# Pacing of the late edge-table scatters on the GpSimd queue in the layer-0 edge phase

A Trainium2 kernel in raw Bass, reviewed for correctness before it was run.

## The reference

~~~python
import numpy as np
import jax
import jax.numpy as jnp
def _softmax(x, axis=-1):
    return jax.nn.softmax(x, axis=axis)
def _gelu(x):
    return jax.nn.gelu(x, approximate=True)
def _silu(x):
    return jax.nn.silu(x)
def _sigmoid(x):
    return jax.nn.sigmoid(x)
def _layernorm(x, axis=-1, eps=1e-05):
    m = jnp.mean(x, axis=axis, keepdims=True)
    v = jnp.var(x, axis=axis, keepdims=True)
    return (x - m) / jnp.sqrt(v + eps)
def _scatter_add(tgt, idx, src, axis=0):
    return tgt.at[idx].add(src)
def _segment_sum(src, seg, n):
    return jax.ops.segment_sum(src, seg, n)
kernel_name = 'mk_gnn_preln_d4_gnn_r16_098c9e'
def setup_inputs(seed: int=0):
    np.random.seed(seed)
    _w = jnp.asarray
    def _rec_inputs():
        import jax
        import jax.numpy as jnp
        _gk = jax.random.key(seed)
        x = -0.000202 + 1 * jax.random.normal(jax.random.fold_in(_gk, 1), (3125, 256), jnp.float32)
        _s = jax.random.randint(jax.random.fold_in(_gk, 2), (50000,), 0, 3125, jnp.int32)
        _d = jax.random.randint(jax.random.fold_in(_gk, 3), (50000,), 0, 3125, jnp.int32)
        _loop = jnp.arange(3125, dtype=jnp.int32)
        src = jnp.concatenate([_s, _d, _loop])
        dst = jnp.concatenate([_d, _s, _loop])
        _o = jnp.argsort(dst, stable=True)
        src = src[_o]
        dst = dst[_o]
        edge_weight = jax.random.uniform(jax.random.fold_in(_gk, 14), (103125,), jnp.float32, 0.0, 0.999999)
        return (x, src, dst, edge_weight)
    x, src, dst, edge_weight = _rec_inputs()
    def _L0_gnn_setup():
        import jax, jax.numpy as jnp
        import numpy as np
        N_NODES = 25000
        N_EDGES = 25000
        D = 256
        key = jax.random.key(seed)
        k1, k2, k3, k4, k5 = jax.random.split(key, 5)
        feat = jax.random.normal(k1, (N_NODES, D), dtype=jnp.float32)
        src = jax.random.randint(k2, (N_EDGES,), 0, N_NODES, dtype=jnp.int32)
        dst = jax.random.randint(k3, (N_EDGES,), 0, N_NODES, dtype=jnp.int32)
        a = float(np.sqrt(6.0 / (D + D)))
        W1 = jax.random.uniform(k4, (D, D), minval=-a, maxval=a, dtype=jnp.float32)
        W2 = jax.random.uniform(k5, (D, D), minval=-a, maxval=a, dtype=jnp.float32)
        b = jnp.zeros((D,), dtype=jnp.float32)
        return {'feat': feat, 'W1': W1, 'W2': W2, 'b': b, 'src': src, 'dst': dst}
    _L0_gnn_all = _L0_gnn_setup()
    _L0_gnn_in = {k: v for k, v in _L0_gnn_all.items() if k in ('W1', 'W2', 'b')}
    del _L0_gnn_all
    def _L1_gnn_setup():
        import jax, jax.numpy as jnp
        import numpy as np
        N_NODES = 6250
        N_EDGES = 100000
        D = 256
        key = jax.random.key(seed)
        ks = jax.random.split(key, 8)
        h6_all = jax.random.normal(ks[0], (N_NODES, D), dtype=jnp.float32)
        edge_index = jax.random.randint(ks[1], (2, N_EDGES), 0, N_NODES, dtype=jnp.int64)
        edge_weight = jax.random.uniform(ks[2], (N_EDGES,), dtype=jnp.float32)
        s = 1.0 / np.sqrt(D)
        W = jax.random.normal(ks[3], (D, D), dtype=jnp.float32) * s
        b = jnp.zeros((D,), dtype=jnp.float32)
        W1 = jax.random.normal(ks[4], (D, D), dtype=jnp.float32) * s
        b1 = jnp.zeros((D,), dtype=jnp.float32)
        W2 = jax.random.normal(ks[5], (D, D), dtype=jnp.float32) * s
        b2 = jnp.zeros((D,), dtype=jnp.float32)
        return {'h6_all': h6_all, 'edge_index': edge_index, 'edge_weight': edge_weight, 'W': W, 'b': b, 'W1': W1, 'b1': b1, 'W2': W2, 'b2': b2}
    _L1_gnn_all = _L1_gnn_setup()
    _L1_gnn_in = {k: v for k, v in _L1_gnn_all.items() if k in ('W', 'b', 'W1', 'b1', 'W2', 'b2')}
    del _L1_gnn_all
    def _L2_gnn_setup():
        import jax, jax.numpy as jnp
        import numpy as np
        V = 6250
        E = 18750
        D = 256
        BN_EPS = 1e-05
        key = jax.random.key(seed)
        ks = jax.random.split(key, 8)
        features = jax.random.normal(ks[0], (V, D), dtype=jnp.float32)
        edges = jax.random.randint(ks[1], (E, 2), 0, V, dtype=jnp.int64)
        s = 1.0 / np.sqrt(D)
        W0 = jax.random.normal(ks[2], (D, D), dtype=jnp.float32) * s
        b0 = jax.random.normal(ks[3], (D,), dtype=jnp.float32) * s
        W1 = jax.random.normal(ks[4], (D, D), dtype=jnp.float32) * s
        b1 = jax.random.normal(ks[5], (D,), dtype=jnp.float32) * s
        gamma = jnp.ones((D,), dtype=jnp.float32)
        beta = jnp.zeros((D,), dtype=jnp.float32)
        return {'features': features, 'edges': edges, 'W0': W0, 'b0': b0, 'W1': W1, 'b1': b1, 'gamma': gamma, 'beta': beta}
    _L2_gnn_all = _L2_gnn_setup()
    _L2_gnn_in = {k: v for k, v in _L2_gnn_all.items() if k in ('W0', 'b0', 'W1', 'b1', 'gamma', 'beta')}
    del _L2_gnn_all
    def _L3_gnn_setup():
        import jax, jax.numpy as jnp
        import numpy as np
        ALPHA = 0.2
        N_NODES = 3125
        N_EDGES = 50000
        IN_DIM = 256
        HEADS = 4
        OUT_DIM = 64
        key = jax.random.key(seed)
        k1, k2, k3, k4, k5, k6 = jax.random.split(key, 6)
        feat = jax.random.normal(k1, (N_NODES, IN_DIM), dtype=jnp.float32)
        src = jax.random.randint(k2, (N_EDGES,), 0, N_NODES, dtype=jnp.int32)
        dst = jax.random.randint(k3, (N_EDGES,), 0, N_NODES, dtype=jnp.int32)
        W = jax.random.normal(k4, (HEADS * OUT_DIM, IN_DIM), dtype=jnp.float32) * 0.05
        attn_l = jax.random.normal(k5, (HEADS, OUT_DIM), dtype=jnp.float32)
        attn_r = jax.random.normal(k6, (HEADS, OUT_DIM), dtype=jnp.float32)
        return {'feat': feat, 'src': src, 'dst': dst, 'W': W, 'attn_l': attn_l, 'attn_r': attn_r}
    _L3_gnn_all = _L3_gnn_setup()
    _L3_gnn_in = {k: v for k, v in _L3_gnn_all.items() if k in ('W', 'attn_l', 'attn_r')}
    del _L3_gnn_all
    return {'x': x, 'src': src, 'dst': dst, 'edge_weight': edge_weight, 'L0_gnn_W1': _L0_gnn_in['W1'], 'L0_gnn_W2': _L0_gnn_in['W2'], 'L0_gnn_b': _L0_gnn_in['b'], 'L1_gnn_W': _L1_gnn_in['W'], 'L1_gnn_b': _L1_gnn_in['b'], 'L1_gnn_W1': _L1_gnn_in['W1'], 'L1_gnn_b1': _L1_gnn_in['b1'], 'L1_gnn_W2': _L1_gnn_in['W2'], 'L1_gnn_b2': _L1_gnn_in['b2'], 'L2_gnn_W0': _L2_gnn_in['W0'], 'L2_gnn_b0': _L2_gnn_in['b0'], 'L2_gnn_W1': _L2_gnn_in['W1'], 'L2_gnn_b1': _L2_gnn_in['b1'], 'L2_gnn_gamma': _L2_gnn_in['gamma'], 'L2_gnn_beta': _L2_gnn_in['beta'], 'L3_gnn_W': _L3_gnn_in['W'], 'L3_gnn_attn_l': _L3_gnn_in['attn_l'], 'L3_gnn_attn_r': _L3_gnn_in['attn_r']}
def reference(x, src, dst, edge_weight, L0_gnn_W1, L0_gnn_W2, L0_gnn_b, L1_gnn_W, L1_gnn_b, L1_gnn_W1, L1_gnn_b1, L1_gnn_W2, L1_gnn_b2, L2_gnn_W0, L2_gnn_b0, L2_gnn_W1, L2_gnn_b1, L2_gnn_gamma, L2_gnn_beta, L3_gnn_W, L3_gnn_attn_l, L3_gnn_attn_r):
    import jax
    import jax.numpy as jnp
    def _L0_gnn_ref(feat, W1, W2, b, src, dst):
        import jax, jax.numpy as jnp
        import numpy as np
        N_NODES = 25000
        N_EDGES = 25000
        D = 256
        n = feat.shape[0]
        ones = jnp.ones(src.shape[0], dtype=feat.dtype)
        out_deg = jnp.maximum(jax.ops.segment_sum(ones, src, num_segments=n), 1.0)
        in_cnt = jax.ops.segment_sum(ones, dst, num_segments=n)
        t1 = feat @ W1
        msg = t1[src] + feat[src] * feat[dst] @ W2
        scale = jnp.sqrt(out_deg[src]) * jnp.sqrt(out_deg[dst])
        msg = msg / scale[:, None]
        agg = jax.ops.segment_sum(msg, dst, num_segments=n)
        embed = jnp.where(in_cnt[:, None] > 0, t1 + agg, jnp.zeros_like(t1))
        embed = embed + b
        embed = jax.nn.leaky_relu(embed, negative_slope=0.01)
        norm = jnp.linalg.norm(embed, axis=1, keepdims=True)
        embed = embed / jnp.maximum(norm, 1e-12)
        return embed
    def _L1_gnn_ref(h6_all, edge_index, edge_weight, W, b, W1, b1, W2, b2):
        import jax, jax.numpy as jnp
        import numpy as np
        N_NODES = 6250
        N_EDGES = 100000
        D = 256
        N = h6_all.shape[0]
        row, col = (edge_index[0], edge_index[1])
        sl = jnp.arange(N, dtype=edge_index.dtype)
        row_sl = jnp.concatenate([row, sl])
        col_sl = jnp.concatenate([col, sl])
        ew_sl = jnp.concatenate([edge_weight, jnp.ones((N,), dtype=edge_weight.dtype)])
        deg = jax.ops.segment_sum(ew_sl, row_sl, num_segments=N)
        dinv = jnp.where(deg > 0, jax.lax.rsqrt(deg), 0.0)
        norm = dinv[row_sl] * ew_sl * dinv[col_sl]
        xw = h6_all @ W
        msgs = xw[col_sl] * norm[:, None]
        h7 = jax.ops.segment_sum(msgs, row_sl, num_segments=N) + b
        h = jax.nn.relu(h7 @ W1 + b1)
        out = h @ W2 + b2
        return out
    def _L2_gnn_ref(features, edges, W0, b0, W1, b1, gamma, beta):
        import jax, jax.numpy as jnp
        import numpy as np
        V = 6250
        E = 18750
        D = 256
        BN_EPS = 1e-05
        num_verts = features.shape[0]
        h_self = jnp.einsum('vd,od->vo', features, W0) + b0
        h_nbr = jnp.einsum('vd,od->vo', features, W1) + b1
        src = jnp.concatenate([edges[:, 0], edges[:, 1]])
        dst = jnp.concatenate([edges[:, 1], edges[:, 0]])
        agg = jax.ops.segment_sum(h_nbr[src], dst, num_segments=num_verts)
        y = h_self + agg
        mean = jnp.mean(y, axis=0)
        var = jnp.var(y, axis=0)
        y_hat = (y - mean) * jax.lax.rsqrt(var + BN_EPS) * gamma + beta
        return jax.nn.relu(y_hat)
    def _L3_gnn_ref(feat, src, dst, W, attn_l, attn_r):
        import jax, jax.numpy as jnp
        import numpy as np
        ALPHA = 0.2
        N_NODES = 3125
        N_EDGES = 50000
        IN_DIM = 256
        HEADS = 4
        OUT_DIM = 64
        n = feat.shape[0]
        ft = (feat @ W.T).reshape(n, HEADS, OUT_DIM)
        a1 = jnp.einsum('nhd,hd->nh', ft, attn_l)
        a2 = jnp.einsum('nhd,hd->nh', ft, attn_r)
        e = jax.nn.leaky_relu(a1[src] + a2[dst], negative_slope=ALPHA)
        m = jax.ops.segment_max(e, dst, num_segments=n)
        ex = jnp.exp(e - m[dst])
        s = jax.ops.segment_sum(ex, dst, num_segments=n)
        a = ex / s[dst]
        msg = ft[src] * a[:, :, None]
        out = jax.ops.segment_sum(msg, dst, num_segments=n)
        out = out.reshape(n, HEADS * OUT_DIM)
        return jax.nn.elu(out)
    edge_index = jnp.stack([src, dst])
    edge_index_t = jnp.stack([src, dst], axis=1)
    h = jnp.maximum(_layernorm(x, axis=-1), 0.0)
    x = x + _L0_gnn_ref(h, L0_gnn_W1, L0_gnn_W2, L0_gnn_b, src, dst)
    h = jnp.maximum(_layernorm(x, axis=-1), 0.0)
    x = x + _L1_gnn_ref(h, edge_index, edge_weight, L1_gnn_W, L1_gnn_b, L1_gnn_W1, L1_gnn_b1, L1_gnn_W2, L1_gnn_b2)
    h = jnp.maximum(_layernorm(x, axis=-1), 0.0)
    x = x + _L2_gnn_ref(h, edge_index_t, L2_gnn_W0, L2_gnn_b0, L2_gnn_W1, L2_gnn_b1, L2_gnn_gamma, L2_gnn_beta)
    h = jnp.maximum(_layernorm(x, axis=-1), 0.0)
    x = x + _L3_gnn_ref(h, src, dst, L3_gnn_W, L3_gnn_attn_l, L3_gnn_attn_r)
    return x
_drawn_inputs = setup_inputs
def setup_inputs(seed=0):
    import zlib
    import numpy as np
    out = dict(_drawn_inputs(seed))
    spreads = {'L0_gnn_b': (0.0, 0.8),
     'L1_gnn_b': (0.0, 0.1),
     'L1_gnn_b1': (0.0, 0.1),
     'L1_gnn_b2': (0.0, 0.1),
     'L2_gnn_gamma': (1.0, 0.2),
     'L2_gnn_beta': (0.0, 0.1)}
    factors = {'L0_gnn_W2': 2.954, 'L2_gnn_b0': 8.0}
    for name, (base, spread) in spreads.items():
        noise = np.random.default_rng([zlib.crc32(name.encode()), seed]).standard_normal(out[name].shape)
        drawn = base * np.exp(spread * noise) if base else spread * noise
        out[name] = jnp.asarray(drawn.astype(out[name].dtype))
    for name, factor in factors.items():
        out[name] = (out[name] * factor).astype(out[name].dtype)
    return out
~~~

## The kernel before

This version passed the check below.

Parts that the change does not touch are left out, as marked.

~~~python
import concourse.bass as bass
from concourse import mybir
import math
from contextlib import ExitStack
F32 = mybir.dt.float32
I32 = mybir.dt.int32
BF16 = mybir.dt.bfloat16
F32R = mybir.dt.float32r
ALU = mybir.AluOpType
ACT = mybir.ActivationFunctionType
AX = mybir.AxisListType
P = 128
N = 3125
D = 256
NT = -(-N // P)
NP = NT * P
E = 103125
EC = -(-E // P)
EP = EC * P
SH = 64
WS = 3 * SH
SB = 8
G = 26
NG = EC // G
GS = 16
GR = 2
NGS = -(-EC // GS)
QB = -(-EC // P)
CALM = 304
assert NG * G == EC and P % GS == 0 and SH % SB == 0
LONG = 8
CELLS = NP * NP
TAIL = 24
KF = EP + EC
MANY = 256
OUT_OF_TABLE = float(2 ** 24)
LN_EPS = 1e-5
H = 4
HD = D // H
FW = HD + 1
def skewed(eng, n, main, late=None, begun=False):
    late = late or (lambda k, s, r: None)
    if not begun:
        main(0, 0, 0)
    with eng.Fori(0, (n - 1) // 2) as i:
        main(2 * i + 1, 1, i)
        late(2 * i, 0, i)
        main(2 * i + 2, 0, i + 1)
        late(2 * i + 1, 1, i)
    if n % 2 == 0:
        main(n - 1, 1, n // 2 - 1)
        late(n - 2, 0, n // 2 - 1)
        late(n - 1, 1, n // 2 - 1)
    else:
        late(n - 1, 0, n // 2)
def overlapped(eng, step):
    assert NT % 2
    m = NT // 2
    step((0, 0, 0), None)
    with eng.Fori(0, m - 1) as i:
        step((2 * i + 1, 1, i), (2 * i, 0))
        step((2 * i + 2, 0, i + 1), (2 * i + 1, 1))
    step((NT - 2, 1, m - 1), (NT - 3, 0))
    step((NT - 1, 0, m), (NT - 2, 1), last=True)
    step(None, (NT - 1, 0))
class Chain:
    def __init__(self, eng, sem):
        self.eng, self.sem, self.n, self.rounds = eng, sem, 0, 0
    def do(self, ins):
        self.n += 1
        ins.then_inc(self.sem, 1)
    def after(self):
        self.eng.wait_ge(self.sem, self.rounds + self.n)
    def run(self, n, per, tile):
        start = self.n
        def counted(k, s, r):
            self.n, self.rounds = start, k * per
            tile(k, s, r)
            assert self.n - start == per, self.n - start
        skewed(self.eng, n, counted)
        self.n, self.rounds = start + n * per, 0
class Shared:
    pass
def build(nc, x_in, src, dst, ew, iota, dstg, vecs, cols, w0, w1, w2, w3, out):
    ctx = ExitStack()
    sems = {}
    def sem(name):
        if name not in sems:
            sems[name] = ctx.enter_context(nc.semaphore(name))
        return sems[name]
    with ctx:
        def sb(name, shape, dt=F32, c=ctx):
            return c.enter_context(nc.sbuf_tensor(name, shape, dt))
        table = nc.dram_tensor("table", [CELLS, 2], F32)
        keyflat = nc.dram_tensor("keyflat", [KF + 2 * EP + TAIL * EC], F32)
        counts = nc.dram_tensor("counts", [NT, P, NT, P], F32)
        counts_b = nc.dram_tensor("counts_b", [NT, P, NT, P], BF16)
        counts_t = nc.dram_tensor("counts_t", [NT, P, NT, P], BF16)
        x1 = nc.dram_tensor("x_kept", [P, NT, D], F32)
        psum = ctx.enter_context(nc.psum_tensor("psum", [P, 8, 512], F32))
# ... lines 101 to 142 left out
def phase_edges_and_l0(nc, sem, sb, a):
# ... lines 144 to 149 left out
    with ctx:
        def buf(name, shape, dt=F32):
            return sb(name, shape, dt, ctx)
        def pieces(flat, *shapes):
            at, got = 0, []
            for dt, *shape in shapes:
                n = -(-math.prod(shape) * (2 if dt == BF16 else 4) // 4)
                assert at + n <= flat.shape[-1], (at, n, flat.shape)
                t = flat[:, at:at + n]
                t = t if dt == F32 else t.bitcast(dt)
                names = "abcd"[:len(shape)]
                got.append(t.rearrange(f"p ({' '.join(names)}) -> p {' '.join(names)}", **dict(zip(names, shape))))
                at += n
            return got
        tk = buf("tk", [P, 2, NT, P, 2])
        zero = tk[:, 1, :, :, :].rearrange("p j d c -> p (j d c)")
        region = buf("region", [P, 3, NP])
        cs = region[:, 0, :].rearrange("p (j d) -> p j d", j=NT)
        half = lambda n: region[:, 1, n * NP // 2:(n + 1) * NP // 2].bitcast(BF16).rearrange("p (j s) -> p j s", j=NT)
        ct, cb = half(0), half(1)
        wt = region[:, 2, :].rearrange("p (j s) -> p j s", j=NT)
        srci, dsti, dst1, dst64, dst512, key, fl, sent, red = pieces(
            region[:, :, :].rearrange("p a n -> p (a n)"), (I32, EC), (I32, EC), (I32, EC), (I32, EC), (I32, EC),
            (F32, EC), (F32, 3, EC), (F32, EC), (F32, 3, P))
        t0, t1, f0 = fl[:, 0, :].bitcast(I32), fl[:, 1, :].bitcast(I32), fl[:, 2, :]
        eq, wF, win, ewin, kb, ewb = pieces(
            acc[:, :, :].rearrange("p t d -> p (t d)"), (BF16, 2, 2, SB * P), (F32, 2, SB * P), (F32, 2, 2, WS),
            (F32, 2, WS), (F32, 2, P), (F32, 2, P))
        io2, hlo, lob, hib = pieces(hx[:, :, :].rearrange("p t d -> p (t d)"), (BF16, P, G), (BF16, 2, P, G),
                                    (BF16, EC), (BF16, EC))
        wl1, hhi, wsp, dstg = pieces(tk[:, 0, :, :, :].rearrange("p j d c -> p (j d c)"), (F32, 4, D),
                                     (BF16, 2, 4, NT * G), (BF16, 3, EC), (I32, GS * P // GR))
        hhi = hhi.rearrange("p s a (n c) -> p s a n c", n=NT)
        ewt = buf("ewt", [P, EC])
        col = buf("l1col", [P, 10])
        bc = buf("bc", [P, 2, D])
        idxT = buf("idxT", [P, EC], I32)
        valT = buf("valT", [P, EC, 2])
        io = buf("io", [P, P])
        identb = buf("identb", [P, P], BF16)
        zbb = buf("zbb", [P, 512], BF16)
        st = buf("st", [P, 6])
        sti = buf("sti", [1, 1], I32)
        gmm = buf("gmm", [GR * NGS, 2])
        ends, endi = buf("ends", [1, 2, NGS]), buf("endi", [1, 2, NGS], I32)
        within = buf("within", [1, 2, NT, NGS], BF16)
        needf, need = buf("needf", [1, NT]), buf("need", [1, NT], I32)
        clr = buf("clr", [1, NGS], I32)
        gm = buf("gm", [P, NT])
        wl0 = buf("wl0", [P, 4, D])
        hk = buf("hk", [P, D])
        q = buf("q", [P, D])
        ab = buf("ab", [P, 2, D])
        abT = buf("abT", [P, 4, P])
        e1 = buf("e1", [P, D])
        e2 = buf("e2", [P, D])
        sq = buf("sq", [P, D])
        msk = buf("msk", [P, 1])
        nrm = buf("nrm", [P, 4])
        od2 = buf("od2", [P, 2, NT])
        od3 = buf("od3", [P, 2, NT])
        g1 = buf("g1", [P, D])
        rest = buf("rest", [P, 2 * P])
        st1, mv1 = buf("st1", [P, 6]), buf("mv1", [P, 2])
        ln1 = buf("ln1", [P, 4])
        pF, pB, pW = psum[:, 0, :], psum[:, 1, :], psum[:, 2, :]
        pt = psum[:, 3, 0:3 * P].rearrange("p (n e) -> p n e", n=3)
        kbp, ewp = psum[:, 4:6, 0:P], psum[:, 4:6, P:P + WS]
        ph = psum[:, 6, 0:4 * NT]
        pg = psum[:, 7, :]
        pq = psum[:, 0, 0:D + 1]
        pab, pe = psum[:, 1, :], psum[:, 1, 0:D]
        pC = psum[:, 2:5, :]
        pL = psum[:, 5:8, :]
        pwz, pbz = psum[:, 4, :], psum[:, 5, 0:2]
        columns = lambda c: min(P, EC - c * P)
        def blocks_of(eng):
            eng.wait_ge(sem("shift"), 1)
            return eng.value_load(sti[0:1, 0:1], min_val=1, max_val=EP // SH + 1)
        block = ctx.enter_context(nc.Block())
        @block.sync
        def _(eng):
            rows = lambda t: t.rearrange("(p c) -> p c", p=P)
            for t, s in ((srci, a.src[0:EP]), (dsti, a.dst[0:EP])):
                eng.dma_start(t, rows(s)).then_inc(sem("ld"), 16)
            for t, s in ((dst1, a.dst[1:EP + 1]), (dst64, a.dst[SH:SH + EP]), (dst512, a.dst[LONG * SH:LONG * SH + EP])):
                eng.dma_start(t, rows(s)).then_inc(sem("ldr"), 16)
            eng.dma_start(ewt[:, :], rows(a.ew[0:EP])).then_inc(sem("ldm"), 16)
            eng.dma_start(dstg[0:GR * NGS, :], a.dstg).then_inc(sem("ldm"), 16)
            eng.dma_start(io[:, :], a.iota).then_inc(sem("ldm"), 16)
            eng.wait_ge(sem("zero"), 2)
            eng.wait_ge(sem("win0"), 48)
            eng.dma_start(xs[:, 0:NT - 1, :], a.x_in[0:(NT - 1) * P, :].rearrange("(t p) d -> p t d", p=P)).then_inc(sem("ldx"), 16)
            eng.dma_start(xs[0:N - (NT - 1) * P, NT - 1, :], a.x_in[(NT - 1) * P:N, :]).then_inc(sem("ldx"), 16)
            eng.dma_start(wl0[:, :, :], a.w0.rearrange("(c p) o -> p c o", p=P)).then_inc(sem("ld3"), 16)
            eng.dma_start(wl1, a.w1[0:2 * D, :].rearrange("(c p) o -> p c o", p=P)).then_inc(sem("ld3"), 16)
            eng.dma_start(wo[:, :, :], a.w1[2 * D:3 * D, :].rearrange("(c p) o -> p c o", p=P)).then_inc(sem("ld3"), 16)
            eng.dma_start(col[:, :], a.cols).then_inc(sem("ld3"), 16)
            for n in range(2):
                eng.dma_start(bc[:, n, :], a.vecs[n:n + 1, :].to_broadcast([P, D])).then_inc(sem("ld3"), 16)
            tz = table.rearrange("(k p c) w -> k p (c w)", k=NT, p=P)
            def clear(k, s, r):
                if s or not isinstance(k, int):
                    eng.wait_ge(sem(f"ztab{1 - s}"), 16 * (r + 1 if s else r))
                    eng.sem_inc(sem("cleared"), 1)
                eng.dma_start(tz[bass.ds(k, 1), :, :].rearrange("a p c -> (a p) c"), zero).then_inc(sem(f"ztab{s}"), 16)
            skewed(eng, NT, clear)
            eng.wait_ge(sem("ztab0"), 16 * (NT - NT // 2))
            eng.sem_inc(sem("cleared"), 1)
            eng.wait_ge(sem("need"), 1)
            def load(k, s, r):
                eng.wait_ge(sem("tv"), 7 * k + 7)
                eng.sem_inc(sem("pass"), 1)
                eng.wait_ge(sem("ct"), k + 1)
                eng.sem_inc(sem("pass"), 1)
                eng.wait_ge(sem("wt"), k + 1)
                eng.sem_inc(sem("pass"), 1)
                if isinstance(k, int):
                    n = eng.value_load(need[0:1, k:k + 1], min_val=1, max_val=NGS)
                else:
                    n = eng.value_load(need[0:1, bass.ds(k, 1)], min_val=1, max_val=NGS)
                eng.wait_ge(sem("done"), n)
                eng.sem_inc(sem("pass"), 1)
                for n, (lo, hi) in enumerate(((0, 12), (12, NT))):
                    eng.dma_start(tk[:, s, lo:hi, :, :].rearrange("p j d c -> p (j d c)"),
                                  tz[bass.ds(k, 1), :, 2 * P * lo:2 * P * hi].rearrange("a p c -> (a p) c"))\
                       .then_inc(sem(f"tk{s}{n}"), 16)
            skewed(eng, NT, load)
            for n in ("cs_out", "cb_out", "ct_out"):
                eng.wait_ge(sem(n), 16 * NT)
        @block.gpsimd
        def _(eng):
            n = [0]
            def do(ins):
                n[0] += 1
                ins.then_inc(sem("pool"), 1)
            do(eng.memset(sent, -1.0))
            do(eng.memset(ident[:, :], 0.0))
            do(eng.memset(zbb[:, :], 0.0))
            do(eng.memset(eps[:, :], LN_EPS))
            eng.wait_ge(sem("pool"), n[0])
            eng.memset(zero, 0.0).then_inc(sem("zero"), 1)
            eng.memset(xs[:, NT - 1, :], 0.0).then_inc(sem("zero"), 1)
            do(eng.affine_select(out=ident[:, :], in_=ident[:, :], compare_op=ALU.not_equal, fill=1.0,
                                 base=0, pattern=[[-1, P]], channel_multiplier=1))
            eng.wait_ge(sem("pool"), n[0])
            eng.tensor_copy(identb[:, :], ident[:, :]).then_inc(sem("const"), 1)
            def finish(g):
                eng.wait_ge(sem(f"scat{g % 2}"), sum(16 * min(GS, EC - GS * h) for h in range(g % 2, g + 1, 2)))
                eng.sem_inc(sem("done"), 1)
            late = 10
            for g in range(NGS):
                if GS * g % P == 0:
                    eng.wait_ge(sem("cols"), GS * g // P + 1)
                if g < late:
                    tiles = eng.value_load(clr[0:1, g:g + 1], min_val=1, max_val=NT)
                    eng.wait_ge(sem("cleared"), tiles)
                    eng.sem_inc(sem("pass"), 1)
                elif g == late:
                    eng.wait_ge(sem("cleared"), NT)
                for c in range(GS * g, min(EC, GS * g + GS)):
                    if c > CALM:
                        eng.wait_ge(sem("rest"), c - CALM)
                    if c >= CALM:
                        eng.memset(rest[:, :], 0.0).then_inc(sem("rest"), 1)
                    eng.indirect_dma_start(out=table, out_offset=bass.IndirectOffsetOnAxis(idxT[:, c:c + 1], 0),
                                           in_=valT[:, c, :], in_offset=None, bounds_check=CELLS - 1,
                                           oob_is_err=False).then_inc(sem(f"scat{g % 2}"), 16)
                    if g and c == min(EC, GS * g + 7) - 1:
                        finish(g - 1)
            finish(NGS - 1)
        @block.vector
        def _(eng):
            ch = Chain(eng, sem("dve"))
            do, after = ch.do, ch.after
            eng.wait_ge(sem("ld"), 32)
            do(eng.scalar_tensor_tensor(out=key, in0=dsti, scalar=float(NP), in1=srci, op0=ALU.mult, op1=ALU.add))
            after()
            eng.sem_inc(sem("key"), 1)
            eng.wait_ge(sem("ldr"), 48)
            do(eng.tensor_tensor(fl[:, 0, :], dsti, dst1, ALU.is_gt))
            do(eng.tensor_tensor(fl[:, 1, :], dsti, dst64, ALU.is_equal))
            do(eng.tensor_tensor(fl[:, 2, :], dsti, dst512, ALU.is_equal))
            after()
            do(eng.tensor_reduce(st[:, 0:3], fl, AX.X, ALU.max))
            after()
            do(eng.tensor_tensor(st[:, 3:4], st[:, 0:1], st[:, 2:3], ALU.max))
            do(eng.tensor_scalar(st[:, 4:5], st[:, 1:2], float(LONG), None, ALU.mult))
            after()
            do(eng.scalar_tensor_tensor(out=st[:, 5:6], in0=st[:, 3:4], scalar=float(EP // SH + 1), in1=st[:, 4:5],
                                        op0=ALU.mult, op1=ALU.max))
            after()
            eng.sem_inc(sem("run"), 1)
            eng.wait_ge(sem("run_t"), 1)
            do(eng.tensor_reduce(st[0:1, 0:1], pg[0:1, 0:P], AX.X, ALU.max))
            after()
            do(eng.tensor_scalar(sti[:, :], st[0:1, 0:1], 1.0, None, ALU.max))
            after()
            eng.sem_inc(sem("shift"), 1)
            eng.sem_inc(sem("free0"), 1)
            eng.sem_inc(sem("free1"), 1)
            eng.sem_inc(sem("we"), 2)
            blocks = blocks_of(eng)
            def extremes():
                eng.wait_ge(sem("ldm"), 48)
                do(eng.tensor_reduce(gmm[:, 0:1], dstg[0:GR * NGS, :], AX.X, ALU.max))
                do(eng.tensor_reduce(gmm[:, 1:2], dstg[0:GR * NGS, :], AX.X, ALU.min))
                after()
                eng.sem_inc(sem("run"), 1)
            def reach():
                eng.wait_ge(sem("run_t"), 2)
                of4 = lambda i: pg[0:1, GR * NGS * i:GR * NGS * (i + 1)].rearrange("p (g r) -> p g r", r=GR)
                do(eng.tensor_reduce(ends[:, 0, :], of4(0), AX.X, ALU.max))
                do(eng.tensor_reduce(ends[:, 1, :], of4(1), AX.X, ALU.min))
                after()
                do(eng.tensor_copy(endi[:, :, :], ends[:, :, :]))
                after()
                do(eng.tensor_scalar(endi[:, :, :], endi[:, :, :], 7, None, ALU.logical_shift_right))
                after()
                do(eng.tensor_copy(ends[:, :, :], endi[:, :, :]))
                after()
                do(eng.tensor_scalar(clr[:, :], ends[:, 0, :], 1.0, None, ALU.add))
                after()
            def dedupe(c):
                s, n = c % 2, columns(c)
                many = lambda t: t.rearrange("p (j e) -> p j e", j=SB)
                def overlap(t):
                    return bass.AP(tensor=t.tensor, offset=t.offset, ap=[*t.ap[:-1], [1, SB], t.ap[-1]])
                def equal(m, b):
# ... lines 379 to 450 left out
            def onehot(g, s, r):
                cols = lambda t: t[:, bass.ds(G * g, G)].unsqueeze(1)
                if not (isinstance(g, int) and g == 0):
                    eng.wait_ge(sem("hfree"), g)
                eng.tensor_tensor(hlo[:, s, :, :], cols(lob).to_broadcast([P, P, G]), io2, ALU.is_equal).then_inc(sem("hot"), 1)
# ... lines 456 to 503 left out
            def step(cur, prev, last=False):
                row = lambda t, k: t[:, bass.ds(k, 1), :].rearrange("p a d -> p (a d)")
                def lift(n):
                    j, z = prev
                    if n < 12:
                        part, more = acc[:, n % 2, 512 * (n // 2):512 * (n // 2) + 512], pL[:, n % 3, :]
                    else:
                        part, more = acc[:, :, 3072:NP], pL[:, 0, 0:2 * P].rearrange("p (o s) -> p o s", o=2)
                    eng.wait_ge(sem("ag"), 13 * j + n + 2)
# ... lines 513 to 521 left out
                def fill(*chunks):
                    if last:
                        for n in chunks:
                            lift(n)
                if prev and cur:
                    eng.wait_ge(sem("wt"), prev[0] + 3)
                    itself(row(wt, prev[0]))
# ... lines 529 to 543 left out
                if prev:
                    for n in range(5 if last else 13):
                        lift(n)
                if prev and not last:
                    own()
                if cur:
# ... lines 550 to 588 left out
        def _(eng):
            kf = lambda t: t.rearrange("(p c) -> p c", p=P)
            eng.wait_ge(sem("pool"), 4)
            for d in (keyflat[0:EP], keyflat[KF + EP:KF + 2 * EP]):
                eng.dma_start(kf(d), sent).then_inc(sem("flat"), 16)
            for d, w in ((keyflat[EP:KF], 1), (keyflat[KF + 2 * EP:KF + 2 * EP + TAIL * EC], TAIL)):
                eng.dma_start(d.rearrange("(p c) -> p c", p=w), sent[0:w, :]).then_inc(sem("flat"), 16)
            eng.wait_ge(sem("key"), 1)
# ... lines 597 to 638 left out
            def take(k, g):
                w = min(4, NT - 4 * g)
                eng.wait_ge(sem("tc"), 7 * k + g + 1)
                if g == 0 and not (isinstance(k, int) and k == 0):
                    eng.wait_ge(sem("cs_out"), 16 * k)
                eng.activation(cs[:, 4 * g:4 * g + w, :].rearrange("p j d -> p (j d)"), pC[:, g % 3, 0:w * P], ACT.Copy)\
# ... lines 645 to 654 left out
            def step(cur, prev, last=False):
# ... lines 656 to 688 left out
                if last:
                    normal(k, hk)
                else:
                    for g in range(3):
                        take(k + 1, g)
# ... lines 694 to 697 left out
        def _(eng):
# ... lines 699 to 762 left out
            def step(cur, prev, last=False):
# ... lines 764 to 777 left out
                def gathered(chunks):
                    j, z = prev
                    of, g = (wt, g1) if cur else (tk[:, 0, :, :, 1], hk)
                    for n in chunks:
                        eng.wait_ge(sem("af"), 13 * j + max(n + 1, 3))
                        if n < 12:
                            mul = mm(pL[:, n % 3, :], g[:, n % 2 * P:n % 2 * P + P], of[:, 4 * (n // 2):4 * (n // 2) + 4, :], True, True)
                        else:
                            for o in range(2):
                                mul = mm(pL[:, 0, o * P:o * P + P], g[:, o * P:o * P + P], of[:, NT - 1, :], True, True)
# ... lines 788 to 822 left out
def phase_l12(nc, sem, sb, a, f):
    psum, xs, hx, ident = a.psum, a.xs, a.hx, a.ident
    flat2 = lambda t: t.rearrange("p a d -> p (a d)")
    with ExitStack() as ctx:
# ... lines 827 to 829 left out
        JC, NB, LAG = 5, 3, 3
        NQ = -(-NT // 4)
# ... lines 832 to 836 left out
        NM = -(-NT // 4)
# ... lines 838 to 853 left out
        NH = h3.shape[1]
# ... lines 855 to 867 left out
        def _(eng):
# ... lines 869 to 871 left out
            for n in range(NQ * JC):
                g, j0 = n // JC, JC * (n % JC)
                nt = len(tiles(g))
                if n >= NB:
                    eng.wait_ge(s_("sum"), n - NB + 1)
                for t, d in ((ca, a.counts_b), (cb, a.counts_t)):
                    eng.dma_start(t[n % NB][:, 0:nt, :, :].rearrange("p k j d -> p k (j d)"),
# ... lines 879 to 964 left out
        def _(eng):
# ... lines 966 to 1007 left out
            for n in range(NM + 2):
                turns = pairs_of(n - 2) if n > 1 else []
                if n < NM:
                    hidden(n)
# ... lines 1012 to 1023 left out
            for n in range(NQ * JC):
# ... lines 1025 to 1033 left out
                if n == 0:
                    eng.wait_ge(m_("low"), (NT + 1) // 2)
                eng.wait_ge(s_("sum"), n + 1)
                for j in range(JC):
                    nt = len(tiles(g))
                    blk = both[:, n % 2, 0:nt, j, :] if nt > 1 else both[:, n % 2, 0, j, 0:cols]
                    for o in range(2):
                        for i in range(2):
                            last = mm(out[:, o, 0:cols], zr[:, i, j0 + j, o * P:(o + 1) * P], blk, False, j0 + j == NT - 1 and i == 1)
                last.then_inc(s_("used"), 1)
            def back(g):
# ... lines 1045 to 1079 left out
        def _(eng):
# ... lines 1081 to 1088 left out
            def add(n):
# ... lines 1090 to 1093 left out
                all_of = lambda t: t[:, 0:nt, :, :].rearrange("p k j d -> p (k j d)")
                eng.tensor_tensor(all_of(both[:, n % 2, :, :, :]), all_of(ca[n % NB]), all_of(cb[n % NB]), ALU.add).then_inc(s_("sum"), 1)
            def scale(n):
                eng.wait_ge(m_("S"), n + 1)
# ... lines 1098 to 1144 left out
            for n in range(2, NQ * JC):
                add(n)
                if n % JC == 3 and n > JC:
                    spread(n // JC - 1)
                if n == 12:
# ... lines 1150 to 1191 left out
            def turned(t):
# ... lines 1193 to 1195 left out
                eng.tensor_copy(flat2(h3T[:, t % 2, :, :]), pT3[:, t % 2, :]).then_inc(s_("h3T"), 1)
            pairs = lambda g: (len(tiles(g)) + 1) // 2 if g < NQ else 0
            def normal(g):
                eng.wait_ge(s_("sd"), g + 1)
# ... lines 1200 to 1207 left out
            for g in range(NQ):
                n = pairs(g + 1)
                for i, t in enumerate(tiles(g)):
                    if i == 0 and n > 1:
                        accept(g + 1, 1)
                    if i == 1 and n:
                        tile_stats(g + 1, 0)
                    if i == 2 and n > 1:
                        tile_stats(g + 1, 1)
                    turned(t)
                    if i == 2 and n:
                        gather(g + 1)
                if pairs(g + 2):
# ... lines 1221 to 1241 left out
def l2_exact(nc, sem, sb, a, f):
    psum, xs, hx, ident = a.psum, a.xs, a.hx, a.ident
    flat2 = lambda t: t.rearrange("p a d -> p (a d)")
    with ExitStack() as ctx:
# ... lines 1246 to 1248 left out
        JC, NB, LAG = 5, 2, 3
        NQ = -(-NT // 4)
# ... lines 1251 to 1255 left out
        pairs_at = a.table.ap().rearrange("(k p t s) w -> k p t (s w)", k=NT, p=P, t=NT)
        landed = lambda n: sum(16 * (1 + len(tiles(m // JC))) for m in range(n % NB, n + 1, NB))
        hT = buf("l2xhT", [P, 2, NP])
        yT = buf("l2xyT", [P, 2, NP])
# ... lines 1260 to 1338 left out
        def _(eng):
# ... lines 1340 to 1360 left out
            for n in range(NQ * JC):
# ... lines 1362 to 1370 left out
                if n == 0:
                    eng.wait_ge(s_("z"), NT)
                eng.wait_ge(s_("sum"), n + 1)
                for j in range(JC):
                    nt = len(tiles(g))
                    blk = ca[:, n % NB, 0:nt, j, :] if nt > 1 else ca[:, n % NB, 0, j, 0:cols]
                    for o in range(2):
                        last = mm(out[:, o, 0:cols], hx[:, j0 + j, o * P:(o + 1) * P], blk, False, j0 + j == NT - 1)
# ... lines 1379 to 1415 left out
        def _(eng):
# ... lines 1417 to 1430 left out
            def add(n):
                nt = len(tiles(n // JC))
                eng.wait_ge(s_(f"c{n % NB}"), landed(n))
                here = ca[:, n % NB, 0:nt, :, :].rearrange("p k j d -> p (k j d)")
                there = cb[:, n % NB, 0:nt, :, :, :].rearrange("p k j s w -> p (k j s) w")[:, :, 0]
                eng.tensor_tensor(here, here, there, ALU.add).then_inc(s_("sum"), 1)
            def take(t):
                eng.wait_ge(s_("Z"), t + 1)
# ... lines 1439 to 1452 left out
            for n in range(2, NQ * JC):
                add(n)
                if n % JC == 3 and n > JC:
                    spread(n // JC - 1)
                if n == 12:
# ... lines 1458 to 1498 left out
            def turned(t):
# ... lines 1500 to 1502 left out
                eng.tensor_copy(flat2(h3T[:, t % 2, :, :]), pT3[:, t % 2, :]).then_inc(s_("h3T"), 1)
            pairs = lambda g: (len(tiles(g)) + 1) // 2 if g < NQ else 0
            def normal(g):
                eng.wait_ge(s_("sd"), g + 2)
# ... lines 1507 to 1513 left out
            for g in range(NQ):
                n = pairs(g + 1)
                for i, t in enumerate(tiles(g)):
                    if i == 0 and n > 1:
                        accept(g + 1, 1)
                    if i == 1 and n:
                        tile_stats(g + 1, 0)
                    if i == 2 and n > 1:
                        tile_stats(g + 1, 1)
                    turned(t)
                    if i == 2 and n:
                        gather(g + 1)
                if pairs(g + 2):
# ... lines 1527 to 1533 left out
BIG = 3.0e38
SPREAD = 80.0
PB = 7
RANGES = [(0, 7), (7, 6), (13, 6), (19, 6)]
# ... lines 1538 to 1579 left out
def lender(nc, ctx):
    sems = {}
    def sem(name):
        if name not in sems:
            sems[name] = ctx.enter_context(nc.semaphore(name))
# ... lines 1585 to 1599 left out
def l3_fast(nc, sem, sb, a, f, out):
    psum, xs, hx, ident = a.psum, a.xs, a.hx, a.ident
    ftx, sc, edges, rr = f.ftx, f.sc, f.edges, f.rr
    rrows = nc.dram_tensor("ratio_rows", [H, NP], F32)
    s_ = lambda n: sem("l3f_" + n)
    with ExitStack() as ctx:
        def buf(name, shape, dt=F32):
            return sb(name, shape, dt, ctx)
        NW, NC = 3, 4
        MOST = RANGES[0][1]
        PASSES = [(i, r) for i in range(H // 2) for r in range(len(RANGES))]
# ... lines 1611 to 1625 left out
        ROWS_AT, TURN_AT, DIVIDE_AT, FINISH_AT, STORE_AT = 6, 3, 6, 10, 16
        WIDE_AT = (17, 20)
        block = ctx.enter_context(nc.Block())
        @block.sync
        def _(eng):
# ... lines 1631 to 1636 left out
            for p, (i, r) in enumerate(PASSES):
                t0, nt = RANGES[r]
                for k in range(NT):
# ... lines 1640 to 1642 left out
                    eng.dma_start(cj[:, n % NC, 0:nt, :], a.counts.ap()[t0:t0 + nt, :, k:k + 1, :].rearrange("k p j d -> p (k j) d"))\
                       .then_inc(s_(f"cj{n % NC}"), 16)
                    if p == 0 and k == ROWS_AT + 9:
                        eng.wait_ge(s_("rows"), 7)
                        eng.dma_start(rrows.ap(), rsb[:, :]).then_inc(s_("rr_out"), 16)
                        eng.wait_ge(s_("rr_out"), 16)
                    if p + 1 < len(PASSES) and k in WIDE_AT:
                        i2, r2 = PASSES[p + 1]
                        h, lo, n2 = 2 * i2 + WIDE_AT.index(k), RANGES[r2][0] * P, RANGES[r2][1] * P
                        eng.dma_start(rb[:, h, lo:lo + n2], rrows.ap()[h:h + 1, lo:lo + n2].to_broadcast([P, n2]))\
                           .then_inc(s_(f"rb{(p + 1) % 2}"), 16)
                    if i and r and k == STORE_AT:
                        store(r - 1)
            store(len(RANGES) - 1)
# ... lines 1657 to 1689 left out
        def _(eng):
            G_ = edges[:, 0:H].unsqueeze(1).to_broadcast([P, NT, H])
# ... lines 1692 to 1697 left out
            def divide(p):
                i, r = PASSES[p]
                t0, nt = RANGES[r]
                short = t0 + nt == NT
                whole = nt - 1 if short else nt
                eng.wait_ge(s_("turned"), p + 1)
                sums = [acc[p % 2][u][:, 0, 0:nt * FW].rearrange("p (t f) -> p t f", f=FW) for u in range(2)]
                parts = [(P, 0, whole)] + ([(N - (NT - 1) * P, whole, nt)] if short else [])
                for u in range(2):
                    for q, lo, hi in parts:
# ... lines 1708 to 1729 left out
            for p, (i, r) in enumerate(PASSES):
                t0, nt = RANGES[r]
                w = width(r)
                if p == 0:
                    eng.wait_ge(s_("rbp"), 2)
                else:
                    eng.wait_ge(s_(f"rb{p % 2}"), 32 * ((p + 1) // 2))
                for k in range(NT):
                    n = NT * p + k
                    if p and k == DIVIDE_AT:
                        divide(p - 1)
                    if p > 4 and k == FINISH_AT:
                        finish(PASSES[p - 1][1])
                    eng.wait_ge(s_(f"cj{n % NC}"), 16 * (n // NC + 1))
# ... lines 1744 to 1753 left out
        def _(eng):
# ... lines 1755 to 1760 left out
            def row(g):
                if g < 2:
                    eng.wait_ge(s_("rbp"), 2)
                else:
                    eng.wait_ge(s_("rows"), g - 1)
                for t in range(4 * g, min(NT, 4 * g + 4)):
# ... lines 1767 to 1777 left out
            for p, (i, r) in enumerate(PASSES):
# ... lines 1779 to 1782 left out
                for k in range(NT):
                    n = NT * p + k
                    if p == 0 and ROWS_AT <= k < ROWS_AT + 7:
                        row(k - ROWS_AT)
                    if p and k == TURN_AT:
                        turn(p - 1)
                    if p == 0:
# ... lines 1790 to 1832 left out
def l3_general(nc, sem, sb, a, ftx, sc, sc02, rr):
    psum, hx, ident = a.psum, a.hx, a.ident
    rows = nc.dram_tensor("rows", [2 * H, NP], F32)
    rrows = nc.dram_tensor("rrows", [2 * H, NP], F32)
# ... lines 1837 to 1917 left out
    with ExitStack() as ctx:
# ... lines 1919 to 1931 left out
        def _(eng):
            def head(h, u, i):
# ... lines 1934 to 1937 left out
                def load(cur, prev):
                    if cur:
                        k, s, half = cur
                        eng.wait_ge(s_("pm"), NT * h + k + (2 if isinstance(k, int) else 1))
                        eng.dma_start(cj[:, s % 2, :, :], a.counts.ap()[:, :, bass.ds(k, 1), :].rearrange("k p j d -> p (k j) d"))\
                           .then_inc(s_(f"cj{s % 2}"), 16)
# ... lines 1944 to 1946 left out
        def _(eng):
            def head(h, u, i):
                def step(cur, prev):
                    if cur:
                        k, s, half = cur
                        eng.wait_ge(s_(f"rb{u}"), 32 * i + 32)
                        eng.wait_ge(s_("mm"), NT * h + k + (4 if isinstance(k, int) else 1))
                        eng.activation(t4[:, s, :], rb[:, u, 0, :], ACT.Identity,
                                       bias=flat2(sc[:, bass.ds(k, 1), bass.ds(h, 1)])).then_inc(s_("t1"), 1)
# ... lines 1956 to 1962 left out
        def _(eng):
            eng.sem_inc(s_("ev"), 2)
            eng.sem_inc(s_("pm"), 2)
            def head(h, u, i):
# ... lines 1967 to 1990 left out
                for b in range(4):
                    n = min(PB, NT - PB * b)
                    av = acc[u][:, b, 0:n * FW].rearrange("p (t f) -> p t f", f=FW)
                    last = eng.tensor_tensor(o[:, PB * b:PB * b + n, bass.ds(HD * h, HD)], av[:, :, 0:HD],
                                             rden[:, PB * b:PB * b + n].unsqueeze(2).to_broadcast([P, n, HD]), ALU.mult)
                    last.then_inc(s_("ev"), 1) if b == 3 else last.then_inc(s_("dn"), 1)
                eng.wait_ge(s_("dn"), 8 * h + 8)
            heads(eng, head)
        @block.tensor
        def _(eng):
            eng.sem_inc(s_("mm"), 4)
            def head(h, u, i):
                def step(cur, prev):
                    if cur:
# ... lines 2005 to 2008 left out
                        for d in range(NT):
                            last = eng.matmul(at_(u, d), t4[:, s, d * P:(d + 1) * P],
                                              ftx[:, bass.ds(k, 1), bass.ds(h, 1), :].rearrange("p a h d -> p (a h d)"),
                                              start=isinstance(k, int) and d % PB == 0, stop=True, skip_group_check=True)
                        last.then_inc(s_("mm"), 1)
                ring4(eng, step)
            heads(eng, head)
def kernel(**inp):
# ... lines 2017 to 2023 left out
    a["src"] = np.concatenate([g["src"], np.full(EP - E, NP - 1, np.int32)])
    a["dst"] = np.concatenate([g["dst"], np.full(EP - E, NP - 1, np.int32), NP + np.arange(EC, dtype=np.int32)])
    a["ew"] = np.concatenate([g["edge_weight"], np.zeros(EP - E + EP + TAIL * EC, np.float32)])
    a["iota"] = np.tile(np.arange(P, dtype=np.float32), (P, 1))
    a["dstg"] = np.concatenate([g["dst"], np.full(NGS * GS * P - E, NP - 1, np.int32)]).reshape(GR * NGS, GS * P // GR)
    a["vecs"] = np.stack([g["L0_gnn_b"], g["L1_gnn_b2"], g["L2_gnn_b0"], g["L2_gnn_b1"], g["L2_gnn_gamma"],
                          g["L2_gnn_beta"], g["L3_gnn_attn_l"].reshape(D), g["L3_gnn_attn_r"].reshape(D)])
# ... lines 2031 to 2036 left out
    args = [nc.dram_tensor("in_" + k, v.shape, mybir.dt.from_np(v.dtype), kind="ExternalInput").ap() for k, v in a.items()]
    out = nc.dram_tensor("out_0", (N, D), F32, kind="ExternalOutput").ap()
# ... lines 2039 to 2042 left out
~~~

## The change

The later columns of the edge scatter, from `CALM` on, were spaced out by a dummy memset of `rest` before each indirect DMA. The new version drops that buffer and limits how many scatters are in flight: before column `c` is issued, GpSimd waits on the scatters' own completion semaphores until the column `AWAY` = 4 places earlier is counted as landed. The report of a finished group through `done` moves from the seventh column of the next group to the fourth. The scattered data, the indices and the consumers of `done` stay as they were.

~~~diff
--- before.py
+++ after.py
@@ -26,8 +26,9 @@
 GR = 2
 NGS = -(-EC // GS)
 QB = -(-EC // P)
 CALM = 304
+AWAY = 4
 assert NG * G == EC and P % GS == 0 and SH % SB == 0
 LONG = 8
 CELLS = NP * NP
 TAIL = 24
@@ -208,9 +209,8 @@
         nrm = buf("nrm", [P, 4])
         od2 = buf("od2", [P, 2, NT])
         od3 = buf("od3", [P, 2, NT])
         g1 = buf("g1", [P, D])
-        rest = buf("rest", [P, 2 * P])
         st1, mv1 = buf("st1", [P, 6]), buf("mv1", [P, 2])
         ln1 = buf("ln1", [P, 4])
         pF, pB, pW = psum[:, 0, :], psum[:, 1, :], psum[:, 2, :]
         pt = psum[:, 3, 0:3 * P].rearrange("p (n e) -> p n e", n=3)
@@ -293,10 +293,13 @@
             do(eng.affine_select(out=ident[:, :], in_=ident[:, :], compare_op=ALU.not_equal, fill=1.0,
                                  base=0, pattern=[[-1, P]], channel_multiplier=1))
             eng.wait_ge(sem("pool"), n[0])
             eng.tensor_copy(identb[:, :], ident[:, :]).then_inc(sem("const"), 1)
+            size = lambda g: min(GS, EC - GS * g)
+            def landed(g, n):
+                eng.wait_ge(sem(f"scat{g % 2}"), sum(16 * size(h) for h in range(g % 2, g, 2)) + 16 * n)
             def finish(g):
-                eng.wait_ge(sem(f"scat{g % 2}"), sum(16 * min(GS, EC - GS * h) for h in range(g % 2, g + 1, 2)))
+                landed(g, size(g))
                 eng.sem_inc(sem("done"), 1)
             late = 10
             for g in range(NGS):
                 if GS * g % P == 0:
@@ -307,16 +310,17 @@
                     eng.sem_inc(sem("pass"), 1)
                 elif g == late:
                     eng.wait_ge(sem("cleared"), NT)
                 for c in range(GS * g, min(EC, GS * g + GS)):
-                    if c > CALM:
-                        eng.wait_ge(sem("rest"), c - CALM)
-                    if c >= CALM:
-                        eng.memset(rest[:, :], 0.0).then_inc(sem("rest"), 1)
+                    i = c - GS * g
+                    if c >= CALM and i >= AWAY:
+                        landed(g, i - AWAY + 1)
+                    elif c >= CALM:
+                        landed(g - 1, size(g - 1) - AWAY + i + 1)
                     eng.indirect_dma_start(out=table, out_offset=bass.IndirectOffsetOnAxis(idxT[:, c:c + 1], 0),
                                            in_=valT[:, c, :], in_offset=None, bounds_check=CELLS - 1,
                                            oob_is_err=False).then_inc(sem(f"scat{g % 2}"), 16)
-                    if g and c == min(EC, GS * g + 7) - 1:
+                    if g and i == min(size(g), AWAY if c >= CALM else 7) - 1:
                         finish(g - 1)
             finish(NGS - 1)
         @block.vector
         def _(eng):
~~~

## The check

The check is the build for the chip, then a run in the instruction-level simulator with its race detector on. The run must end, and the outputs must be finite and agree with the reference within bounds. The ways it can end:

A. it passes
B. a data race: two accesses to the same memory (SBUF, PSUM or DRAM) that nothing orders, a PSUM bank conflict among them
C. a semaphore race: a wait that different increments can meet, or an increment or clear that is not ordered with a wait and can change what the wait sees
D. deadlock or hang: instructions wait on each other for ever, whether the build finds the cycle, the simulator stops, or the run times out
E. NaN or inf turns up in an output or on the way
F. wrong values: finite, but they differ from the reference by more than the check allows
G. a read of memory that was never written or still holds another tile's data, or an access out of bounds
H. the build refuses the kernel: no space, an operand or instruction that the hardware rules do not allow, or a check of the builder such as low-precision accumulation
I. the chip stops the program with an error

## The review, before the run

**Sizes.** E = 103125 gives EC = 806 columns. GS = 16 gives NGS = 51 groups, the last of 6 columns. CALM = 304 = 19·16, so the new branches run for all of groups 19 to 50 and never start inside a group.

**Wait totals.** `landed(g, n)` waits on `scat{g % 2}` for all earlier groups of that parity plus `16 * n`.
- At c = 304 (g = 19, i = 0) the call is `landed(18, 13)`, that is scat0 >= 9·256 + 208 = 2512. All 16 scatters of group 18 are issued by then, so 2560 is reachable.
- At c = 308 it is `landed(19, 1)`, scat1 >= 2304 + 16 = 2320, with columns 304 to 307 issued.
- In group 50, i = 0..3 wait on group 49 for 13 to 16 columns. i = 4 and 5 wait on group 50 for 1 and 2.

No wait asks for an increment that is still to be issued behind it, so there is no deadlock.

**`done`.** `finish(g - 1)` runs once per group, at i = 6 below CALM and at i = 3 from group 19 on. The last group is closed by `finish(NGS - 1)`. There are still 51 increments in group order, and each follows a wait for the complete total of its parity. At that point the other groups' scatters in flight use the other semaphore. The table loads on SP, gated by `need` and `done`, keep a sound order.

**Data.** `idxT` and `valT` are still guarded by `sem("cols")`. Clearing of the table is guarded by `cleared`, complete from group 10 on. The scatters' destinations and `bounds_check` are untouched. `rest` was only a delay: in the code shown, its one user and its semaphore are deleted together with it. SBUF use falls. No arithmetic, shape or dtype changes.

**Least trusted place: the partial waits on `scat0` and `scat1`.** Before the change, every visible wait on these semaphores asked for the sum of everything issued on that parity. Only the full set of increments could satisfy it.

The new waits ask for less than what is outstanding. At c = 304, 13 of group 18's 16 scatters are to be counted while all 16 may be in flight. At c = 308, 16 counts are wanted while four scatters, 64 counts, are in flight on scat1. In the steady state, `landed(g, i - AWAY + 1)` leaves three further scatters incrementing the same semaphore.

The 16 counts wanted at c = 308 can be column 304's, column 305's, or a mixture. Nothing in the code orders these completions. The Trainium skill's "DMA: Bandwidth & Descriptors" says that each participating engine posts its own +1. It adds that with two DMAs in flight on one semaphore a wait can pass before the earlier one has landed. Being on one GpSimd queue does not make the completions ordered.

As pacing this is harmless to the numbers: no data is released on these waits, and `finish` repeats the full wait before `done`. A detector that demands a definite set of increments behind each wait objects regardless of what the wait protects.

The rest of the kernel appears built around that demand. `clear` alternates `ztab0` and `ztab1` and republishes through `cleared`. The two halves of a table load have separate semaphores `tk{s}{n}`. Count loads are split by buffer (`cj{n % NC}`, `c{n % NB}`), and the scatter groups alternate parity. The changed lines are the only ones visible that wait for a prefix of the DMAs outstanding on one semaphore.

The way it could pass is a detector that treats scatters from one GpSimd queue as completing in issue order. Then each prefix names one fixed set of increments, and nothing else in the change is at risk.

**Chances.** A 0.25, B 0.04, C 0.63, D 0.02, E 0.01, F 0.02, G 0.01, H 0.01, I 0.01.

Forecast: C

## The result

The version failed with a semaphore race.

~~~text
SemaphoreRace: Pool (I-1290) waits for semaphore $126 scat0 >= 2512, which can be met by Pool (I-1240) (incremented it to 2320), Pool (I-1243) (incremented it to 2336), Pool (I-1246) (incremented it to 2352), Pool (I-1249) (incremented it to 2368), Pool (I-1252) (incremented it to 2384), Pool (I-1255) (incremented it to 2400), Pool (I-1258) (incremented it to 2416), Pool (I-1263) (incremented it to 2432), Pool (I-1266) (incremented it to 2448), Pool (I-1269) (incremented it to 2464), Pool (I-1272) (incremented it to 2480), Pool (I-1275) (incremented it to 2496), Pool (I-1278) (incremented it to 2512) and also by Pool (I-1249) (incremented it to 2368), Pool (I-1252) (incremented it to 2384), Pool (I-1255) (incremented it to 2400), Pool (I-1258) (incremented it to 2416), Pool (I-1263) (incremented it to 2432), Pool (I-1266) (incremented it to 2448), Pool (I-1269) (incremented it to 2464), Pool (I-1272) (incremented it to 2480), Pool (I-1275) (incremented it to 2496), Pool (I-1278) (incremented it to 2512), Pool (I-1281) (incremented it to 2528), Pool (I-1284) (incremented it to 2544), Pool (I-1287) (incremented it to 2560): on hardware the wait may pass after either.
~~~

## The repair

A later version passed the same check. Against the failing version:

~~~diff
--- before.py
+++ after.py
@@ -21,19 +21,18 @@
 WS = 3 * SH
 SB = 8
 G = 26
 NG = EC // G
 GS = 16
 GR = 2
 NGS = -(-EC // GS)
 QB = -(-EC // P)
 CALM = 304
-AWAY = 4
 assert NG * G == EC and P % GS == 0 and SH % SB == 0
 LONG = 8
 CELLS = NP * NP
 TAIL = 24
 KF = EP + EC
 MANY = 256
 OUT_OF_TABLE = float(2 ** 24)
 LN_EPS = 1e-5
 H = 4
@@ -204,18 +203,19 @@
         abT = buf("abT", [P, 4, P])
         e1 = buf("e1", [P, D])
         e2 = buf("e2", [P, D])
         sq = buf("sq", [P, D])
         msk = buf("msk", [P, 1])
         nrm = buf("nrm", [P, 4])
         od2 = buf("od2", [P, 2, NT])
         od3 = buf("od3", [P, 2, NT])
         g1 = buf("g1", [P, D])
+        rest = buf("rest", [P, P])
         st1, mv1 = buf("st1", [P, 6]), buf("mv1", [P, 2])
         ln1 = buf("ln1", [P, 4])
         pF, pB, pW = psum[:, 0, :], psum[:, 1, :], psum[:, 2, :]
         pt = psum[:, 3, 0:3 * P].rearrange("p (n e) -> p n e", n=3)
         kbp, ewp = psum[:, 4:6, 0:P], psum[:, 4:6, P:P + WS]
         ph = psum[:, 6, 0:4 * NT]
         pg = psum[:, 7, :]
         pq = psum[:, 0, 0:D + 1]
         pab, pe = psum[:, 1, :], psum[:, 1, 0:D]
@@ -288,44 +288,40 @@
             do(eng.memset(zbb[:, :], 0.0))
             do(eng.memset(eps[:, :], LN_EPS))
             eng.wait_ge(sem("pool"), n[0])
             eng.memset(zero, 0.0).then_inc(sem("zero"), 1)
             eng.memset(xs[:, NT - 1, :], 0.0).then_inc(sem("zero"), 1)
             do(eng.affine_select(out=ident[:, :], in_=ident[:, :], compare_op=ALU.not_equal, fill=1.0,
                                  base=0, pattern=[[-1, P]], channel_multiplier=1))
             eng.wait_ge(sem("pool"), n[0])
             eng.tensor_copy(identb[:, :], ident[:, :]).then_inc(sem("const"), 1)
-            size = lambda g: min(GS, EC - GS * g)
-            def landed(g, n):
-                eng.wait_ge(sem(f"scat{g % 2}"), sum(16 * size(h) for h in range(g % 2, g, 2)) + 16 * n)
             def finish(g):
-                landed(g, size(g))
+                eng.wait_ge(sem(f"scat{g % 2}"), sum(16 * min(GS, EC - GS * h) for h in range(g % 2, g + 1, 2)))
                 eng.sem_inc(sem("done"), 1)
             late = 10
             for g in range(NGS):
                 if GS * g % P == 0:
                     eng.wait_ge(sem("cols"), GS * g // P + 1)
                 if g < late:
                     tiles = eng.value_load(clr[0:1, g:g + 1], min_val=1, max_val=NT)
                     eng.wait_ge(sem("cleared"), tiles)
                     eng.sem_inc(sem("pass"), 1)
                 elif g == late:
                     eng.wait_ge(sem("cleared"), NT)
                 for c in range(GS * g, min(EC, GS * g + GS)):
-                    i = c - GS * g
-                    if c >= CALM and i >= AWAY:
-                        landed(g, i - AWAY + 1)
-                    elif c >= CALM:
-                        landed(g - 1, size(g - 1) - AWAY + i + 1)
+                    if c > CALM:
+                        eng.wait_ge(sem("rest"), c - CALM)
+                    if c >= CALM:
+                        eng.memset(rest[:, :], 0.0).then_inc(sem("rest"), 1)
                     eng.indirect_dma_start(out=table, out_offset=bass.IndirectOffsetOnAxis(idxT[:, c:c + 1], 0),
                                            in_=valT[:, c, :], in_offset=None, bounds_check=CELLS - 1,
                                            oob_is_err=False).then_inc(sem(f"scat{g % 2}"), 16)
-                    if g and i == min(size(g), AWAY if c >= CALM else 7) - 1:
+                    if g and c == min(EC, GS * g + 7) - 1:
                         finish(g - 1)
             finish(NGS - 1)
         @block.vector
         def _(eng):
             ch = Chain(eng, sem("dve"))
             do, after = ch.do, ch.after
             eng.wait_ge(sem("ld"), 32)
             do(eng.scalar_tensor_tensor(out=key, in0=dsti, scalar=float(NP), in1=srci, op0=ALU.mult, op1=ALU.add))
             after()
~~~

## Which parts matter

Each of these was run through the same check:

- only the part of the repair at lines 213 to 213 (from `st1, mv1 = buf("st1", [P, 6]), buf("mv1", [P, 2])`) of the failing version: failed with a semaphore race, as before
- only the part of the repair at lines 322 to 322 (from `if g and i == min(size(g), AWAY if c >= CALM else 7) - 1:`) of the failing version: failed with a semaphore race, as before
- the repair without its part at lines 30 to 30 (from `AWAY = 4`) of the failing version: passed the check
- the repair without its part at lines 297 to 301 (from `size = lambda g: min(GS, EC - GS * g)`) of the failing version: passed the check

## Why

**The fault.** From column `CALM` on, the loop waits for some, but not all, of the scatters in flight on one semaphore:

- `landed(g, i - AWAY + 1)` for `i >= AWAY`
- `landed(g - 1, size(g - 1) - AWAY + i + 1)` for the first three columns of a group (before the fourth, i = 3, the same call asks for the whole of group g - 1 and is a full wait)

Every scatter of a group adds 16 to the same semaphore, through `.then_inc(sem(f"scat{g % 2}"), 16)`.

**The arithmetic.** `CALM` is 304 = 19·16, so the first new wait stands before column 304, with g = 19 and i = 0. It is `landed(18, 13)`. The even groups 0 to 16 are nine groups of 256, so the target is 9·256 + 13·16 = 2304 + 208 = 2512. This is the message's `scat0 >= 2512`.

What is settled by then is 2304. `finish(16)` waited for it after the seventh column of group 17. Group 18 then issued columns 288 to 303 on scat0, and nothing in the code waited for any of them.

The message lists exactly these sixteen scatters: I-1240 (to 2320) is column 288 and I-1287 (to 2560) is column 303. The gap of five between I-1258 and I-1263, where the others are three apart, is the place of `finish(17)` after the seventh column.

So 13 completions are wanted out of 16 outstanding. The tool's first set is columns 288 to 300. Its second set is columns 291 to 303. Either brings the semaphore to 2512, so the wait does not say that column 300 and those before it have landed, which is what the line is written to mean.

Most later waits have the same form. Before column 308, `landed(19, 1)` wants 16 counts of scat1 while four scatters are outstanding. The tool printed only the first wait.

**Why the older form passed.** `finish` waits for the sum of everything issued on its parity. The scatters then in flight from the next group use the other semaphore. Only one set of increments can meet such a wait.

**The repair.** The hunk that matters replaces the two `landed` branches in the column loop by the wait on `rest` and the memset. Each `rest` wait asks for all the memsets issued so far, so it is not ambiguous. No partial wait on `scat0` or `scat1` remains.

The runs narrow this down:

- Restoring the `rest` buffer alone still raced.
- Restoring the old `finish` condition alone still raced.
- Leaving `AWAY = 4` in place passed.
- Leaving the `size` and `landed` helpers in place passed. `finish` then calls `landed(g, size(g))`, so the helper is innocent and the partial count passed to it is the fault.

The loop hunk was not run alone. It uses `rest` and removes `i`, which the newer `finish` condition reads, so it needs those two parts in order to build. The buffer's size is not the cause: `[P, 2 * P]` passed in the earlier version and `[P, P]` passes in the repair.

**Cure or silence.** The race is removed, not hidden, because the ambiguous waits are gone. The limit of four scatters in flight goes with them: the memset spaces the issue out and waits for no scatter to land. A version that keeps the limit would give each scatter in flight its own semaphore, used in rotation and waited for in full before reuse; this is not run.

**Not settled.** Nothing shown says what the pacing from column 304 on protects, if anything, beyond speed.

## On a chip

The ambiguity is real on a chip: by the Trainium skill's "DMA: Bandwidth & Descriptors", each engine posts its own +1, and a wait can pass on a later DMA's completions when two in flight share a semaphore. In the code shown such an early pass only lets GpSimd issue the next scatter sooner, since `finish` still waits for the full total before `done`, so wrong values are not expected. This rests on that page and on the code; no chip run is shown.

## The review in hindsight

The review forecast a semaphore race and named the tool's very wait: `landed(18, 13)`, scat0 >= 2512, before column 304. The step that decided it was to count what is outstanding as well as what is reachable: "At c = 304, 13 of group 18's 16 scatters are to be counted while all 16 may be in flight." The check for deadlock, that the target can be reached, passes here. The further question, whether only one set of increments reaches it, is the one that fails.

It also kept the harmless waits apart from the faulty ones. It saw that `finish` asks for the full total of a parity, and the run that kept `landed` inside `finish` and passed bears this out. Its remaining doubt, that the detector might take scatters of one GpSimd queue as completing in issue order, is closed by the message, which lists completions of one Pool queue in two alternative sets. No real flaw.

## What to carry to other kernels

When a wait on a DMA semaphore is lowered from the full total to a part of it, count the increments that may be outstanding at that point. If more are outstanding than the wait needs, different DMAs can meet it, even when all were issued from one queue. To bound the number of DMAs in flight, use one semaphore per slot in flight, as the Trainium skill's DMA page advises, or wait for the full total of a group while the next group counts on another semaphore. That a wait is only pacing and releases no data does not exempt it from the race check.
